# A change to a kernel

A Trainium2 kernel in raw Bass. Each change is traced through the code before it is run; then its result is given, and at the end why.

## The inputs

From the reference program:

~~~python
kernel_name = 'mk_adj_preln_d4_adj_r2_5a9217'
~~~

The reference program's inputs, by name, type and shape:

~~~text
x: float32 [2048, 128]
adj: float32 [2048, 2048]
L0_gnn_weight: float32 [128, 128]
L0_gnn_att_weight: float32 [4, 64]
L2_gnn_W: float32 [3, 128, 128]
L3_gnn_W: float32 [128, 128]
L3_gnn_a: float32 [1, 256]
~~~

## The kernel

This version passes the check below. Parts that the changes do not touch are left out, as marked.

~~~python
import math
import concourse.bass as bass
from concourse import mybir
from contextlib import ExitStack
F32 = mybir.dt.float32
F32R = mybir.dt.float32r
I32 = mybir.dt.int32
BF16 = mybir.dt.bfloat16
ALU = mybir.AluOpType
ACT = mybir.ActivationFunctionType
AX_X = mybir.AxisListType.X
P = 128
N = 2048
T = N // P
D = 128
H = 4
F = D // H
F1 = F + 1
HALF = N // 2
HT = T // 2
GT = 4
NG = T // GT
BANK = 512
PW = 3 * D + 2
PC = 3 * D + 1
WC = H * F1 + H
WP = D + 2 * H
PG = -(-T // 3)
CHUNKS = ((0, 6), (6, 13), (13, 16))
# ... lines 30 to 35 stand in the diff
TINY = 1.2e-38
KB = 1024
LOW = 1.25
def gnn_stack(nc, x, adj, w0, att0, w2, w3, a3, out):
    ctx = ExitStack()
    with ctx:
        def at(name, kb, shape, dt=F32):
            return nc.alloc_sbuf_tensor_at(name, shape, dt, offset=int((kb + LOW) * KB))
        def sem(name):
            return ctx.enter_context(nc.semaphore(name))
        A = at("A", 0, [P, T, N], BF16)
        ATr = at("ATr", 0, [P, T, HALF], F32R)
        AT = at("AT", 64, [P, T, N], BF16)
        X = at("X", 128, [P, T, D])
        WX = at("WX", 136, [P, T, WC])
        WH = WX[:, :, 0:H * F1].rearrange("p t (h f) -> p t h f", f=F1)
        B = 144.5
# ... lines 53 to 89 left out
        accs = [at(f"accs_{b}", B + 15.375 + 6.03125 * b, [P, GT, PC]) for b in range(2)]
        pcs2 = at("pcs2", 171.9375, [P, T, 2 * D], F32R)
        pcs = at("pcs", 187.9375, [P, T, PW], BF16)
        h1 = at("h1", B, [P, T, D])
        h2 = [at(f"h2_{b}", 200 + 2 * b, [P, GT, D]) for b in range(2)]
        Ar = [at(f"Ar_{b}", 8 * b, [P, T, P], F32R) for b in range(4)]
        pcs1 = at("pcs1", 32, [P, T, 2 * D], F32R)
# ... lines 97 to 99 left out
        hTs = [at(f"hTs_{b}", B + 64 + 2 * b, [P, BANK]) for b in range(2)]
# ... lines 101 to 106 left out
        zb = [at(f"zb_{b}", 168 + 4 * b, [P, HT, P]) for b in range(2)]
# ... lines 108 to 119 left out
        accs3 = [at(f"accs3_{b}", 152 + 6.03125 * b, [P, GT, PC]) for b in range(2)]
        pcs3 = at("pcs3", 176, [P, T, 2 * D], F32R)
# ... lines 122 to 191 left out
        bank = [ctx.enter_context(nc.psum_tensor(f"bank{i}", [P, BANK], F32)) for i in range(8)]
# ... lines 193 to 199 left out
        h_ready = sem("h_ready")
# ... lines 201 to 275 left out
        pieces_ready = sem("pieces_ready")
        ar_even = sem("ar_even")
        ar_odd = sem("ar_odd")
        mm_bank = sem("mm_bank")
        mm_copied = sem("mm_copied")
        shift_ready = sem("shift_ready")
        h1_ready = sem("h1_ready")
        acc_used = sem("acc_used")
# ... lines 284 to 306 left out
        CREDIT = {uv_free: 2, p_free: 2, oT_ready: 4, o_turned: 2, o_kept: 2, at_copied[0]: 2, at_copied[1]: 2, mm_copied: 2,
                  some_ready: 2, gathered: 2, w_copied: 2, e_copied: 2, pc_ready: 4,
                  g3_used: 2, e3_copied: 2, num3_bank: 8, acc_used: 2, t_ready: 4, att3_ready: 8, att3_used: 8, un3_kept: 2,
# ... lines 310 to 312 left out
        def choose(engine, layer, by_slots, over_all):
            first = layer == 0
            engine.wait_ge(choice, 2 if first else 3)
            flag = engine.alloc_register(f"dense_{layer}_" + str(engine.engine).split(".")[-1])
            engine.reg_load(flag, (dense if first else dense3)[0:1, 0:1])
# ... lines 318 to 321 left out
        def sweep(engine, tile_step):
            for it in range(2):
                tile_step(it, it)
            with engine.Fori(1, HT - 1) as g:
# ... lines 326 to 331 left out
        def rounds(engine, lead, follow):
# ... lines 333 to 336 left out
            with engine.Fori(0, T // 4 - 1) as g:
# ... lines 338 to 343 left out
        def steps(engine, lead, follow, turn=None):
            lead(0, 0, 0)
            for half in range(2):
                s0 = T * half
                with engine.Fori(0, HT - 1) as g:
                    for b in range(2):
                        lead(s0 + 2 * g + b + 1, 2 * g + b + 1, (b + 1) % 2)
                        follow(s0 + 2 * g + b, 2 * g + b, b, half)
                lead(s0 + T - 1, T - 1, 1)
                follow(s0 + T - 2, T - 2, 0, half)
                if half == 0:
                    if turn is not None:
                        turn()
                    lead(T, 0, 0)
                follow(s0 + T - 1, T - 1, 1, half)
        block = ctx.enter_context(nc.Block())
        @block.sync
        def _(sp):
            sp.dma_start(X[:, :, :], x.rearrange("(t p) f -> p t f", p=P)).then_inc(x_loaded, 16)
            def load(it, b):
                sp.dma_start(a32[b][:, :], adj[bass.ds(it * P, P), :]).then_inc(a_loaded[b], 16)
            for b in range(4):
                load(b, b)
            with sp.Fori(1, NG) as g:
# ... lines 368 to 373 left out
            def by_slots():
# ... lines 375 to 383 left out
                for b in range(2):
                    sp.wait_ge(g_kept[b], 16 * HT)
                    sp.wait_ge(a_kept[b], 16 * HT)
# ... lines 387 to 390 left out
                sp.wait_ge(acc_used, 2 * NG + 2)
# ... lines 392 to 427 left out
        def _(pool):
# ... lines 429 to 441 left out
            def rstd_of(layer):
                for q in range(NG):
                    ts = slice(GT * q, GT * q + GT)
                    pool.wait_ge(var_ready, NG * layer + q + 1)
                    nc.gpsimd.tensor_tensor(rstd[:, ts], var[:, ts], power[:, ts], ALU.pow).then_inc(rstd_ready, 1)
            def diagonal(dst, col, n):
# ... lines 448 to 451 left out
                nc.gpsimd.tensor_tensor(dst[:, :].rearrange("p (t q) -> p t q", q=P),
                                        ident[:, :].unsqueeze(1).to_broadcast([P, 4, P]),
                                        col.unsqueeze(2).to_broadcast([P, 4, P]), ALU.mult).then_inc(diag_ready, 1)
            rstd_of(0)
# ... lines 456 to 460 left out
            for q in range(4):
# ... lines 462 to 468 left out
                for k, (dst, x0, x1) in enumerate((
# ... lines 470 to 473 left out
                    if x1 is None:
                        step = nc.gpsimd.tensor_copy(dst, x0)
                    else:
                        step = nc.gpsimd.tensor_tensor(dst, x0, x1, ALU.subtract)
# ... lines 478 to 480 left out
            def over_all():
# ... lines 482 to 485 left out
                with pool.Fori(0, 2) as g:
                    for e in range(2):
                        h = 2 * g + e
                        pool.wait_ge(oT_ready, 4 * g + 2 * e + 2)
                        nc.gpsimd.tensor_copy(whc[e][:, :, :], WH[:, :, bass.ds(h, 1), :].rearrange("p t o f -> p t (o f)")).then_inc(cur_ready, 1)
                        nc.gpsimd.tensor_copy(cc[e][:, :], c1col[:, bass.ds(h, 1), :].rearrange("p o t -> p (o t)")).then_inc(cur_ready, 1)
                        nc.gpsimd.tensor_copy(cc2[e][:, :], c2col[:, bass.ds(h, 1), :].rearrange("p o t -> p (o t)")).then_inc(cur_ready, 1)
                        for half in range(2):
                            for k in range(4):
                                col = (pmcol, p2col)[k // 2]
                                t0 = HT * half + 4 * (k % 2)
                                diagonal(diag[k % 2], col[:, bass.ds(h, 1), t0:t0 + 4].rearrange("p o t -> p (o t)"),
                                         16 + 16 * g + 8 * e + 4 * half + k)
                pool.wait_ge(bc_bank, 48)
            def by_slots():
                for b in range(4):
                    nc.gpsimd.memset(zc[b][0:HP, NC - 1, :, :], 0.0).then_inc(zc_zero, 1)
                pool.sem_inc(diag_ready, 48)
                pool.wait_ge(zc_zero, 4)
            choose(pool, 0, by_slots, over_all)
            def rstd_group(layer, q):
                ts = slice(GT * q, GT * q + GT)
                pool.wait_ge(var_ready, NG * layer + q + 1)
                nc.gpsimd.tensor_tensor(rstd[:, ts], var[:, ts], power[:, ts], ALU.pow).then_inc(rstd_ready, 1)
            def even_tile(t, done):
# ... lines 511 to 523 stand in the diff
            rstd_group(3, NG - 1)
            for q in range(NG):
                t_diagonal(q)
            def over_all3():
                n0 = 52
                pool.wait_ge(logits_ready, 2)
                for b in range(2):
                    pool.wait_ge(g3_loaded[b], 16)
                    pool.wait_ge(a3_loaded[b], 16)
                pool.wait_ge(qt_ready, NG)
                pool.wait_ge(bc_bank, n0)
                pool.wait_ge(bc_copied, n0)
                for k in range(8):
                    diagonal(diag3[k % 2], (c3, r3)[k // 4][:, 4 * (k % 4):4 * (k % 4) + 4], n0 + k)
                pool.wait_ge(bc_bank, n0 + 8)
                pool.wait_ge(bc_copied, n0 + 8)
                def z_step(jt, s=None):
                    for q in range(2):
                        if s is not None:
# ... lines 543 to 545 left out
                        nc.gpsimd.tensor_tensor(zb[q][:, :, :],
                                                cB3[:, bass.ds(jt * P, P)].unsqueeze(1).to_broadcast([P, HT, P]),
                                                r3[:, HT * q:HT * q + HT].unsqueeze(2).to_broadcast([P, HT, P]),
                                                ALU.add).then_inc(z_ready, 1)
                def lo_step(s, jt, b):
                    for q in range(2):
                        pool.wait_ge(den_ready, 2 * s + q + 1)
                        qs = slice(HT * q, HT * q + HT)
# ... lines 554 to 560 left out
                def att_step(s, jt, b, half):
# ... lines 562 to 570 left out
            for t in range(0, T, 2):
                even_tile(t, 3 * T + max(0, t - 3))
        @block.scalar
        def _(act):
# ... lines 575 to 581 left out
            def convert(it):
                act.wait_ge(a_loaded[it % 4], 16 * (it // 4) + 16)
                nc.scalar.copy(A[:, it, :], a32[it % 4][:, :]).then_inc(a_ready, 1)
            def second_half(it):
                act.wait_ge(at_bank[1], it + 1)
                nc.scalar.copy(AT[:, HT:T, P * it:P * it + P],
                               bankb[2 * (it % 2) + 1][:, :].rearrange("p (j i) -> p j i", j=HT)).then_inc(at_copied[1], 1)
            def turned(q):
                act.wait_ge(hT_banks, q + 1)
                nc.scalar.copy(hT0[:, q * BANK:(q + 1) * BANK], bank[4 + q % 2][:, :]).then_inc(hT_ready, 1)
            convert(0)
            convert(1)
            turned(0)
            turned(1)
            convert(2)
            turned(2)
            turned(3)
# ... lines 599 to 611 left out
            def over_all():
                act.wait_ge(tau_stored, 16)
                for n in range(16):
                    act.wait_ge(bc_bank, n + 1)
                    nc.scalar.copy(cB[n // 4][:, (n % 4) * BANK:(n % 4 + 1) * BANK], bank[4 + n % 2][:, :]).then_inc(bc_copied, 1)
                with act.Fori(0, 2) as g:
                    for e in range(2):
                        for half in range(2):
                            u = 4 * g + 2 * e + half
                            for k in range(4):
                                n = 16 + 4 * u + k
                                lo = HALF * half + BANK * (k % 2)
                                act.wait_ge(bc_bank, n + 1)
                                nc.scalar.copy((pmB, p2B)[k // 2][:, lo:lo + BANK], bank[4 + k % 2][:, :]).then_inc(bc_copied, 1)
                            act.wait_ge(bc_copied, 16 + 4 * u + 4)
                            act.wait_ge(cur_ready, 6 * g + 3 * e + 3)
                            hs = slice(HALF * half, HALF * half + HALF)
# ... lines 629 to 634 left out
                            nc.scalar.copy(oT[half][:, 0:BANK], bank[2 * half][0:F1, :])
                            nc.scalar.copy(oT[half][:, BANK:HALF], bank[2 * half + 1][0:F1, :]).then_inc(oT_ready, 1)
# ... lines 637 to 644 left out
            def slot_copies(it, b):
                act.wait_ge(gathered, it + 3)
                act.wait_ge(pc_used, it + 1)
                nc.scalar.copy(wc[b][:, :, :].rearrange("p c w -> p (c w)"), bank[b % 2][:, 0:NC * WC]).then_inc(w_copied, 1)
# ... lines 649 to 651 left out
                nc.scalar.copy(ATc[b % 2][:, :, :].rearrange("p c i -> p (c i)"),
                               bank[2 + b % 2][:, 0:NC * P]).then_inc(e_copied, 1)
            def copy_output(it):
                act.wait_ge(pc_used, it + 5)
                if not isinstance(it, int):
                    apart(act)
                nc.scalar.copy(Oc[:, bass.ds(it, 1), :, :].rearrange("p o h f -> p (o h f)"),
                               bank[7][:, 0:H * F1]).then_inc(oc_copied, 1)
            def previous_output(it, b):
                if isinstance(it, int) and it == T - 1:
                    for k in range(2):
                        act.wait_ge(g_kept[k], 16 * HT)
                    for q in range(NG - 1):
                        relu(q)
                if not isinstance(it, int) or it > 0:
                    copy_output(it - 1)
            def by_slots():
                rounds(act, slot_copies, previous_output)
                copy_output(T - 1)
                for b in range(2):
# ... lines 672 to 705 stand in the diff
                        turned(q - 1)
                    if turned is not None and q >= 2:
                        projected(q - 2)
                if turned is not None:
                    projected(NG - 2)
                    turned(NG - 1)
                    projected(NG - 1)
            def turned_group(dst, use):
                def run(q):
                    act.wait_ge(hT_banks, 4 * use + q + 1)
                    if q >= 2:
                        act.wait_ge(proj_banks, GT * (q - 1) if use == 1 else T + 2 * q - 2)
                    nc.scalar.copy(dst[q % 2][:, :], bank[2 + q % 2][:, :]).then_inc(hT_ready, 1)
                return run
            def projected2(q):
                for t in range(GT * q, GT * q + GT):
                    act.wait_ge(proj_banks, t + 1)
                    nc.scalar.copy(ys[:, t, :], bank[4 + t % 4][:, 0:3 * D]).then_inc(proj_ready, 1)
            def projected3(q):
                act.wait_ge(proj_banks, T + 2 * q + 1)
                nc.scalar.copy(XW[:, GT * q:GT * q + 3, :].rearrange("p t f -> p (t f)"), bank[4][:, 0:3 * (D + 2)])
                nc.scalar.copy(XW[:, GT * q + 3, :], bank[7][:, 0:D + 2]).then_inc(proj_ready, 1)
                act.wait_ge(proj_ready, T + q + 1)
                ts = slice(GT * q, GT * q + GT)
                nc.scalar.activation(q3[:, ts].unsqueeze(2), XW[:, ts, D:D + 1], ACT.Exp, scale=0.99).then_inc(q3_ready, 1)
                act.wait_ge(proj_banks, T + 2 * q + 2)
                js = slice(q * BANK, q * BANK + BANK)
                half, k = HP * (q % 2), BANK * (q // 2)
# ... lines 734 to 740 stand in the diff
            for q in range(NG):
                act.wait_ge(bc_bank, 48 + q + 1)
                nc.scalar.copy(tB3[:, q * BANK:q * BANK + BANK], bank[6 - 4 * (q % 2)][:, :]).then_inc(bc_copied, 1)
            def broadcast_copies(n0):
                act.wait_ge(bc_copied, n0)
                for k in range(8):
                    act.wait_ge(bc_bank, n0 + k + 1)
                    nc.scalar.copy((cB3, rB3)[k // 4][:, (k % 4) * BANK:(k % 4 + 1) * BANK], bank[4 + k % 2][:, :]).then_inc(bc_copied, 1)
                act.wait_ge(bc_copied, n0 + 8)
            def over_all3():
                for b in range(2):
                    act.wait_ge(g3_loaded[b], 16)
                    act.wait_ge(a3_loaded[b], 16)
                broadcast_copies(52)
                def den_step(s, jt, b):
                    act.wait_ge(num_bank, 2 * s + 2)
                    for q in range(2):
# ... lines 758 to 761 left out
                        nc.scalar.copy(den_hi[b][:, HT * q:HT * q + HT, :], z).then_inc(den_ready, 1)
                def dT_step(s, jt, b, half):
                    for c in range(2):
                        act.wait_ge(att_ready, 2 * s + c + 1)
                        apart(act)
                        lo = HALF * half + BANK * c
                        nc.scalar.activation(dT[c][:, :], rB3[:, lo:lo + BANK], ACT.Exp, bias=c3[:, bass.ds(jt, 1)])
                        nc.scalar.activation(dv[c][:, :], rB3[:, lo:lo + BANK], ACT.Exp, bias=c3s[:, bass.ds(jt, 1)],
                                             scale=0.01).then_inc(dT_ready, 1)
                    act.wait_ge(att_free, s + 1)
                    nc.scalar.copy(xwc[b][:, :], XW[:, bass.ds(jt, 1), 0:D].rearrange("p o f -> p (o f)")).then_inc(xw_cur, 1)
                steps(act, den_step, dT_step)
                for q in range(4):
                    act.wait_ge(u_bank, q + 1)
                    nc.scalar.copy(uT[:, q * BANK:(q + 1) * BANK], bank[4 + q][:, :]).then_inc(uT_ready, 1)
                for q in range(4):
                    act.wait_ge(u_turned, q + 1)
                    nc.scalar.copy(Un[:, 4 * q:4 * q + 4, :].rearrange("p t f -> p (t f)"), bank[q][:, :]).then_inc(un_ready, 1)
# ... lines 780 to 786 left out
            def keep3(it, b):
# ... lines 788 to 790 left out
                nc.scalar.activation(Un[:, bass.ds(it, 1), :].rearrange("p o f -> p (o f)"), bank[6 + b][:, 0:D], ACT.Copy,
                                     scale=um3[:, bass.ds(it, 1)]).then_inc(un3_kept, 1)
# ... lines 793 to 805 left out
        def _(pe):
# ... lines 807 to 812 left out
            def turn_tile(it):
                pe.wait_ge(a_ready, it + 1)
                for grp in range(2):
                    pe.wait_ge(at_copied[grp], it + 1)
                    for k in range(HT):
                        jt = HT * grp + k
                        last = nc.tensor.transpose(bankb[2 * (it % 2) + grp][:, P * k:P * k + P],
                                                   A[:, it, P * jt:P * jt + P], identb[:, :])
                    last.then_inc(at_bank[grp], 1)
                pe.wait_ge(some_ready, it + 1)
                for jt in range(T):
                    last = nc.tensor.matmul(bank[6 + it % 2][:, jt:jt + 1], A[:, it, P * jt:P * jt + P], onesb[:, 0:1],
                                            start=True, stop=True)
                last.then_inc(edge_bank, 1)
            def turn_h(q):
                pe.wait_ge(h_ready, q + 1)
# ... lines 829 to 886 left out
            for first, end in CHUNKS:
                for jt in range(first, end - 1):
                    nc.tensor.matmul(ranks[:, :, jt + 1:end], onesb[:, :],
                                     some[:, :, jt:jt + 1].to_broadcast([P, T, end - 1 - jt]), start=False, stop=False)
# ... lines 891 to 897 left out
            def over_all():
                for n in range(16):
                    broadcast(diag, n, n % 2)
                with pe.Fori(0, 2) as g:
                    for e in range(2):
                        for half in range(2):
                            u = 4 * g + 2 * e + half
# ... lines 905 to 908 left out
                            for jt in range(T):
                                pe.wait_ge(p_ready, T * u + jt + 1)
                                for c in range(2):
                                    last = nc.tensor.matmul(bank[2 * half + c][0:F1, :], whc[e][:, jt, :],
# ... lines 913 to 917 left out
                            for t in range(HT):
                                last = nc.tensor.matmul(bank[6 + half][:, F1 * t:F1 * t + F1], oT[half][:, P * t:P * t + P],
                                                        ident[0:F1, 0:F1], start=True, stop=True)
                            last.then_inc(o_turned, 1)
            def gather(it, b):
# ... lines 923 to 925 left out
                for c, (first, end) in enumerate(CHUNKS):
                    for jt in range(first, end):
                        for k in range(3):
                            nc.tensor.matmul(bank[b % 2][:, WC * c:WC * c + WC], G[b % 2][:, jt, :], whp[:, jt, k, :],
                                             start=jt == first and k == 0, stop=jt == end - 1 and k == 2)
                        last = nc.tensor.matmul(bank[2 + b % 2][:, P * c:P * c + P], G[b % 2][:, jt, :],
                                                AT[:, jt, bass.ds(it * P, P)], start=jt == first, stop=jt == end - 1)
                last.then_inc(gathered, 1)
            def prepare(it, b):
                if not isinstance(it, int) or it < T - 1:
                    gather(it + 1, (b + 1) % 4)
            def slot_output(it, b):
                pe.wait_ge(pc_ready, it + 5)
                pe.wait_ge(w_copied, it + 3)
                if not isinstance(it, int) or it > 0:
                    pe.wait_ge(oc_copied, it)
                for h in range(H):
                    for c in range(NC):
                        last = nc.tensor.matmul(bank[7][:, F1 * h:F1 * h + F1], zc[b][:, c, h, :],
                                                wc[b][:, c, F1 * h:F1 * h + F1], start=c == 0, stop=c == NC - 1)
                last.then_inc(pc_used, 1)
            def by_slots():
                pe.wait_ge(pieces0_ready, 25)
                pe.wait_ge(zc_zero, 4)
                gather(0, 0)
# ... lines 951 to 990 stand in the diff
                    project(NG - 1)
            def turn_group(layer, use):
                def run(q):
                    pe.wait_ge(h_ready, NG * layer + q + 1)
                    if q >= 2:
                        pe.wait_ge(hT_ready, 4 * use + q - 1)
                    for k in range(GT):
                        last = nc.tensor.transpose(bank[2 + q % 2][:, P * k:P * k + P], (h2, h3)[use - 1][q % 2][:, k, :], ident[:, :])
                    last.then_inc(hT_banks, 1)
                return run
            def project2(q):
                pe.wait_ge(hT_ready, 4 + q + 1)
                for t in range(GT * q, GT * q + GT):
                    if t >= 4:
                        pe.wait_ge(proj_ready, t - 3)
                    k = t % GT
                    nc.tensor.matmul(bank[4 + t % 4][:, 0:3 * D], hTs[q % 2][:, P * k:P * k + P],
                                     W2[:, :, :].rearrange("p k o -> p (k o)"), start=True, stop=True).then_inc(proj_banks, 1)
            def project3(q):
                pe.wait_ge(hT_ready, 8 + q + 1)
                pe.wait_ge(proj_ready, T + q)
                for k in range(GT):
                    last = nc.tensor.matmul(bank[4 + 3 * (k // 3)][:, (D + 2) * (k % 3):(D + 2) * (k % 3) + D + 2],
                                            hTs3[q % 2][:, P * k:P * k + P], W3[:, :], start=True, stop=True)
# ... lines 1015 to 1025 stand in the diff
            def t_row(q):
                pe.wait_ge(diag_ready, 48 + q + 1)
                if q >= 2:
                    pe.wait_ge(bc_copied, 48 + q - 1)
                nc.tensor.matmul(bank[6 - 4 * (q % 2)][:, :], ones[:, :], diag3[q % 2][:, :], start=True,
                                 stop=True).then_inc(bc_bank, 1)
            t_row(0)
            t_row(1)
            pe.wait_ge(qt_ready, NG)
            def over_all3():
                t_row(2)
                t_row(3)
                pe.wait_ge(bc_copied, 52)
                for k in range(8):
                    broadcast(diag3, 52 + k, k % 2)
                pe.wait_ge(bc_copied, 60)
                for c in range(4):
                    last = nc.tensor.matmul(bank[4 + c][:, :], zeros[:, :], zeros[:, 0:1].to_broadcast([P, BANK]),
                                            start=True, stop=False)
                def num_step(s, jt, b):
                    pe.wait_ge(lo_ready, 2 * s + 2)
                    pe.wait_ge(num_free, 2 * s + 2)
                    for kt in range(T):
                        if isinstance(s, int) and s % T == 0:
                            pe.wait_ge(atr_ready, s + kt + 1)
                        for part, den in enumerate((den_hi, den_lo)):
                            for c in range(2):
                                last = nc.tensor.matmul(bank[2 * b + c][:, :], den[b][:, kt, :],
                                                        ATr[:, kt, BANK * c:BANK * c + BANK],
                                                        start=kt == 0 and part == 0, stop=kt == T - 1 and part == 1)
                                if kt == T - 1 and part == 1:
                                    last.then_inc(num_bank, 1)
                def u_step(s, jt, b, half):
                    pe.wait_ge(xw_cur, s + 1)
                    for c in range(2):
                        pe.wait_ge(att_ready, 2 * s + c + 3)
                        last = nc.tensor.matmul(bank[4 + 2 * half + c][:, :], xwc[b][:, :], mx[c][:, :], start=False,
# ... lines 1063 to 1075 left out
            def gather3(it, b):
                pe.wait_ge(g3_loaded[b], 8 * (it - b) + 16)
                pe.wait_ge(e3_copied, it + 1)
                for c, (first, end) in enumerate(CHUNKS):
                    for jt in range(first, end):
                        last = nc.tensor.matmul(bank[4 + b][:, 6 * c:6 * c + 6], G3[b][:, jt, :],
                                                rp[:, jt, :, :].rearrange("p w k -> p (w k)"),
                                                start=jt == first, stop=jt == end - 1)
                last.then_inc(g3_used, 1)
            def num3(it, b, p):
                pe.wait_ge(a3_loaded[b], 8 * (it - b) + 16)
                for part in range(NC - 1):
                    pe.wait_ge(denc_ready, 3 * it + part + 1)
                    for c in (2 * p, 2 * p + 1):
                        pe.wait_ge(t_ready, 4 * it + c + 1)
                        for k in range(4):
                            j0 = P * (4 * c + k)
                            nc.tensor.matmul(bank[c][:, P * k:P * k + P], denc[b][:, part, j0:j0 + P],
                                             ATc3[b][:, part, :], start=k == 0 and part == 0, stop=False,
                                             skip_group_check=True)
                pe.wait_ge(denc_ready, 3 * it + 3)
                for k in range(4):
                    j0 = BANK * p + P * k
                    for c in (2 * p, 2 * p + 1):
                        rows = slice(HP * (c % 2), HP * (c % 2) + HP)
                        last = nc.tensor.matmul(bank[c][:, P * k:P * k + P], denw[b][rows, j0:j0 + P],
                                                ATc3[b][rows, NC - 1, :], start=False, stop=k == 3, skip_group_check=True)
# ... lines 1103 to 1111 left out
                last.then_inc(att3_used, 1)
            def tile3(it, b):
                for p in range(2):
                    num3(it, b, p)
                    if within(it, -1):
                        u3(it - 1, 1 - b, 2 * p)
                        u3(it - 1, 1 - b, 2 * p + 1)
                if within(it, 2):
                    gather3(it + 2, b)
            def by_slots3():
                pe.wait_ge(rp_ready, 8)
                gather3(0, 0)
                t_row(2)
                gather3(1, 1)
                t_row(3)
                pe.wait_ge(bc_copied, 52)
                sweep(pe, tile3)
# ... lines 1129 to 1135 stand in the diff
            def then(instruction):
                done[0] += 1
                instruction.then_inc(vec, 1)
                dve.wait_ge(vec, done[0])
            def counted(by_slots, over_all):
                before, after = done[0], []
                def run(part):
                    done[0] = before
                    part()
                    after.append(done[0])
                    if done[0] < after[0]:
                        dve.sem_inc(vec, after[0] - done[0])
                    done[0] = after[0]
                return lambda: run(by_slots), lambda: run(over_all)
            def group(q):
                return slice(GT * q, GT * q + GT)
            def moments(q):
# ... lines 1153 to 1160 left out
            def normal(layer, q, dst):
                dve.wait_ge(rstd_ready, NG * layer + q + 1)
                for t in range(GT * q, GT * q + GT):
                    last = nc.vector.tensor_scalar(dst[:, t, :], X[:, t, :], mv[:, t, 0:1], rstd[:, t:t + 1],
                                                   ALU.subtract, ALU.mult)
                then(last)
                then(nc.vector.tensor_scalar(dst[:, group(q), :], dst[:, group(q), :], 0.0, None, ALU.max))
                dve.sem_inc(h_ready, 1)
            def split(src, dst, q, tmp):
                d = dst[:, group(q), :]
# ... lines 1171 to 1174 left out
                dve.sem_inc(pieces_ready, 1)
            def split_wide(src, dst, q):
                hi = dst[:, group(q), 0:D]
                then(nc.vector.tensor_copy(hi, src))
                then(nc.vector.tensor_tensor(dst[:, group(q), D:2 * D], src, hi.bitcast(F32), ALU.subtract))
                dve.sem_inc(pieces_ready, 1)
            def join_wide(src, q, dst):
                then(nc.vector.tensor_tensor(dst[:, :, :], src[q % 2][:, :, D:2 * D], src[q % 2][:, :, 0:D], ALU.add))
                dve.sem_inc(acc_used, 1)
            def normal_group(layer, use, q, ring):
# ... lines 1185 to 1193 left out
                dve.sem_inc(h_ready, 1)
            def join(src, number, q, dst):
                a = src[q % 2]
                then(nc.vector.tensor_tensor(dst[:, :, :], a[:, :, 2 * D:3 * D], a[:, :, D:2 * D], ALU.add))
                then(nc.vector.tensor_tensor(dst[:, :, :], dst[:, :, :], a[:, :, 0:D], ALU.add))
                dve.sem_inc(acc_used, 1)
# ... lines 1200 to 1203 left out
            def first_half(it):
                dve.wait_ge(at_bank[0], it + 1)
                nc.vector.tensor_copy(AT[:, 0:HT, P * it:P * it + P],
                                      bankb[2 * (it % 2)][:, :].rearrange("p (j i) -> p j i", j=HT)
# ... lines 1208 to 1305 left out
            def shift(q):
# ... lines 1307 to 1309 left out
                dve.sem_inc(h_ready, 1)
            def first_splits():
                then(nc.vector.memset(pcs[:, :, 3 * D:PW], 1.0))
                for q in range(NG - 1):
                    dve.wait_ge(h1_ready, q + 1)
                    split(h1[:, group(q), :], pcs, q, rest)
            def over_all():
# ... lines 1317 to 1321 left out
                for it in range(T):
                    for h in range(H):
                        then(nc.vector.tensor_tensor_reduce(out=junk[:, :], in0=A[:, it, :], in1=cB[h][:, :], scale=1.0,
# ... lines 1325 to 1341 left out
                with dve.Fori(0, 2) as g:
                    for e in range(2):
                        for half in range(2):
                            u = 4 * g + 2 * e + half
                            for jt in range(T):
# ... lines 1347 to 1352 left out
                                nc.vector.tensor_tensor(pb[b][:, :], ub[b][:, :], AT[:, jt, HALF * half:HALF * half + HALF],
# ... lines 1354 to 1357 left out
                            nc.vector.tensor_copy(O[:, HT * half:HT * half + HT, bass.ds(2 * g + e, 1), :].rearrange("p t o f -> p t (o f)"),
                                                  bank[6 + half][:, 0:HT * F1].rearrange("p (t f) -> p t f", f=F1)
# ... lines 1360 to 1390 left out
            def by_slots():
# ... lines 1392 to 1405 left out
                for b in range(2):
                    dve.wait_ge(g_kept[b], 16 * HT)
                    dve.wait_ge(a_kept[b], 16 * HT)
# ... lines 1409 to 1412 left out
            one_hot(0, 0)
            one_hot(1, 1)
            choose(dve, 0, *counted(by_slots, over_all))
            shift(NG - 1)
            dve.wait_ge(h1_ready, NG)
            split(h1[:, group(NG - 1), :], pcs, NG - 1, rest)
            def layer1(q):
                dve.wait_ge(mm_copied, GT * q + GT + 2)
                gq = group(q)
                dg = accs[q % 2][:, :, 3 * D:PC].rearrange("p t o -> p (t o)")
                then(nc.vector.tensor_scalar(inv[:, gq], dg, 0.0, None, ALU.is_equal))
                then(nc.vector.tensor_tensor(deg[:, gq], dg, inv[:, gq], ALU.add))
                then(nc.vector.reciprocal(deg[:, gq], deg[:, gq]))
                then(nc.vector.tensor_scalar(inv[:, gq], dg, 0.0, None, ALU.not_equal))
                then(nc.vector.tensor_tensor(inv[:, gq], inv[:, gq], deg[:, gq], ALU.mult))
                join(accs, 0, q, sg)
                then(nc.vector.tensor_tensor(sg[:, :, :], sg[:, :, :], inv[:, gq].unsqueeze(2).to_broadcast([P, GT, D]),
# ... lines 1430 to 1445 stand in the diff
                then(nc.vector.scalar_tensor_tensor(sg[:, :, :], sg[:, :, :], 2.0, ys[:, group(q), D:2 * D], ALU.mult,
                                                    ALU.add))
                split_wide(sg[:, :, :], pcs1, q)
            def layer2(q):
                dve.wait_ge(mm_copied, 2 * T + GT * q + GT + 2)
                join_wide(accs2, q, sg3)
                then(nc.vector.tensor_tensor(sg3[:, :, :], sg3[:, :, :], ys[:, group(q), 0:D], ALU.add))
                then(nc.vector.tensor_tensor(X[:, group(q), :], X[:, group(q), :], sg3[:, :, :], ALU.add))
                moments(q)
                normal_group(3, 2, q, h3)
            nc.vector.tensor_copy(last3[:, :, 0:1], zeros[:, 0:NC].unsqueeze(2)).then_inc(rp_ready, 1)
            nc.vector.tensor_copy(last3[:, :, 1:2], ident[:, P - 1:P].to_broadcast([P, NC]).unsqueeze(2)).then_inc(rp_ready, 1)
            dve.wait_ge(rp_ready, 2)
            def scaled(q0, q1):
                dve.wait_ge(proj_ready, T + q1)
                ts = slice(GT * q0, GT * q1)
                part = 1.0 / (1 << HALVINGS)
# ... lines 1463 to 1500 left out
            def over_all3():
                def narrow(half, tiles):
                    for kt in tiles:
                        nc.vector.tensor_copy(ATr[:, kt, :], AT[:, kt, HALF * half:HALF * half + HALF]).then_inc(atr_ready, 1)
# ... lines 1505 to 1510 left out
                def rec_step(s, jt, b, half):
# ... lines 1512 to 1528 left out
                for q in range(NG - 1):
                    split_wide(Un[:, group(q), :], pcs3, q)
            def edges3(it, b):
                dve.wait_ge(g3_used, it + 3)
                pieces = bank[4 + b][:, 0:6 * NC].rearrange("p (c w k) -> p c w k", w=2, k=3)
# ... lines 1534 to 1536 left out
                nc.vector.tensor_tensor(ul, last3[:, :, :].unsqueeze(3), pieces[:, :, :, 2:3], ALU.add).then_inc(rc_seq, 1)
                dve.wait_ge(rc_seq, 3 * it + 1)
                nc.vector.tensor_tensor(ul, ul, pieces[:, :, :, 1:2], ALU.add).then_inc(rc_seq, 1)
                dve.wait_ge(rc_seq, 3 * it + 2)
                nc.vector.tensor_tensor(ul, ul, pieces[:, :, :, 0:1], ALU.add).then_inc(rc_seq, 1)
# ... lines 1542 to 1549 left out
            def own3(it, b):
# ... lines 1551 to 1554 left out
                nc.vector.tensor_tensor(dTc[b][:, :, :],
                                        tB3[:, bass.ds(it * P, P)].unsqueeze(1).to_broadcast([P, T, P]),
# ... lines 1557 to 1574 left out
            def tile3(it, b):
                for c in range(4):
# ... lines 1577 to 1587 left out
                    if not within(it, 1) and c < NG - 1:
                        if c == 0:
                            dve.wait_ge(un3_kept, GT * (NG - 1) + 2)
                        split_wide(Un[:, group(c), :], pcs3, c)
# ... lines 1592 to 1605 left out
            split_wide(Un[:, group(NG - 1), :], pcs3, NG - 1)
            for q in range(NG):
                dve.wait_ge(mm_copied, 3 * T + GT * q + GT + 2)
# ... lines 1609 to 1627 left out
~~~

## The check

Each version is built for the chip and then run in the instruction-level simulator with its race detector on. The run must end, and the outputs must be finite and agree with the reference within bounds. A version can fail by a data race, a semaphore race, a deadlock, NaN or inf, wrong values, a read of memory that it has not written, or a refusal by the build. The simulator fills memory that was never written with NaN and refuses most reads of bytes that still belong to an earlier tile. The race detector takes semaphore waits and drains, with what follows from them, as order. Queue order serves between TensorE's matmuls and transposes, except in the row-tile case below; on another engine it does not order a compute instruction's write after an earlier compute instruction's read, whatever the distance. It also counts as data races, when nothing orders them, two engines on one PSUM bank and 32-partition quadrant, reads included; two matmuls from different row tiles of one tiling mode into one bank and quadrant; and two Pool instructions in which different Q7 cores both read or both write the same 16 partitions, the cores being counted from each operand's start partition. A wait on an engine's compute instruction covers its earlier compute instructions. Most reads of SBUF or PSUM bytes last written under another tensor's name are refused, padding included.

## Change 1, to the kernel above

~~~diff
--- before.py
+++ after.py
@@ -30,6 +30,9 @@
 HP = P // 2
 JW = CHUNKS[2][0]
 NC = len(CHUNKS)
+EARLY = T - GT
+AHEAD = 6
+WIDE = (None, (0, 1, 2), (1, 6, 0), (0, 1, 2))
 EPS = 1e-5
 TAYLOR = 11
 HALVINGS = 3
@@ -511,13 +514,20 @@
                 pool.wait_ge(mm_bank, done)
                 nc.gpsimd.tensor_copy(Ar[t % 4][:, :, :], AT[:, :, t * P:t * P + P]).then_inc(ar_even, 1)
             rstd_of(1)
-            rstd_of(2)
-            for t in range(0, T, 2):
-                even_tile(t, T + max(0, t - 3))
+            for q in range(NG - 1):
+                rstd_group(2, q)
+            for t in (0, 2):
+                even_tile(t, T)
+            rstd_group(2, NG - 1)
+            pool.wait_ge(h_ready, 3 * NG)
+            for t in range(4, T, 2):
+                even_tile(t, T + t - 3)
             for t in range(0, T, 2):
                 even_tile(t, 2 * T + t - 3)
-                if t % 4 == 2 and t >= 6:
-                    rstd_group(3, t // 4 - 1)
+                if t in (2 * GT, 3 * GT):
+                    rstd_group(3, t // GT - 2)
+                    pool.wait_ge(h_ready, 3 * NG + t // GT - 1)
+            rstd_group(3, NG - 2)
             def t_diagonal(q):
                 pool.wait_ge(exp3_ready, q + 1)
                 diagonal(diag3[q % 2], t3[:, slice(GT * q, GT * q + GT)], 48 + q)
@@ -672,34 +682,38 @@
                     act.wait_ge(a_kept[b], 16 * HT)
                 act.sem_inc(bc_copied, 48)
             choose(act, 0, by_slots, over_all)
-            def products(dst, number, columns, turned=None, projected=None):
-                for q in range(NG):
-                    act.wait_ge(acc_used, NG * number + q + 1)
-                    with act.Fori(0, GT // 2) as g:
-                        for b in range(2):
-                            act.wait_ge(mm_bank, T * number + GT * q + 2 * g + b + 1)
-                            nc.scalar.copy(dst[q % 2][:, bass.ds(2 * g + b, 1), 0:columns].rearrange("p o n -> p (o n)"),
-                                           bank[b][:, 0:columns]).then_inc(mm_copied, 1)
-                    if turned is not None and q >= 1:
-                        turned(q - 1)
-                    if turned is not None and q >= 2:
-                        projected(q - 2)
-                if turned is not None:
-                    projected(NG - 2)
-                    turned(NG - 1)
-                    projected(NG - 1)
+            def first_products(turned, projected):
+                for t in range(T):
+                    q = t // GT
+                    if t % GT == 0:
+                        act.wait_ge(acc_used, q + 1)
+                    act.wait_ge(mm_bank, t + 1)
+                    nc.scalar.copy(accs[q % 2][:, t % GT, 0:PC],
+                                   bank[t if t < AHEAD else (t - AHEAD) % 2][:, 0:PC]).then_inc(mm_copied, 1)
+                    if t == 2 * GT - 1:
+                        turned(0)
+                    if t == 3 * GT - 1:
+                        turned(1)
+                        projected(0)
+                turned(2)
+                projected(1)
+                projected(2)
+                odd_tile(1, T)
+                turned(NG - 1)
+                projected(NG - 1)
             def odd_tile(t, done):
                 act.wait_ge(mm_bank, done)
                 nc.scalar.copy(Ar[t % 4][:, :, :], AT[:, :, t * P:t * P + P]).then_inc(ar_odd, 1)
             def wide_products(dst, number, turned=None, projected=None):
                 for t in (1, 3):
-                    odd_tile(t, T * number + (0 if number != 2 else t - 3))
+                    if number != 1 or t == 3:
+                        odd_tile(t, T * number + (0 if number != 2 else t - 3))
                 for q in range(NG):
                     act.wait_ge(acc_used, NG * number + q + 1)
                     for k in range(GT):
                         t = GT * q + k
                         act.wait_ge(mm_bank, T * number + t + 1)
-                        nc.scalar.copy(dst[q % 2][:, k, 0:2 * D], bank[t % 2][:, 0:2 * D]).then_inc(mm_copied, 1)
+                        nc.scalar.copy(dst[q % 2][:, k, 0:2 * D], bank[WIDE[number][t % 3]][:, 0:2 * D]).then_inc(mm_copied, 1)
                         if k % 2 == 1 and t + 4 < T:
                             odd_tile(t + 4, T * number + t + 1)
                     if turned is not None and q >= 1:
@@ -734,7 +748,7 @@
                 nc.scalar.activation(qBw[half:half + HP, k:k + BANK], bank[5][half:half + HP, :], ACT.Exp, scale=0.99)
                 nc.scalar.activation(qB3[:, js], bank[5][:, :], ACT.Exp, scale=0.99).then_inc(qt_ready, 1)
             relu(NG - 1)
-            products(accs, 0, PC, turned_group(hTs, 1), projected2)
+            first_products(turned_group(hTs, 1), projected2)
             wide_products(accs, 1)
             nc.scalar.preload_act_table_set("natural_log_exp_and_others")
             wide_products(accs2, 2, turned_group(hTs3, 2), projected3)
@@ -951,40 +965,51 @@
                 rounds(pe, prepare, slot_output)
                 pe.sem_inc(bc_bank, 48)
             choose(pe, 0, by_slots, over_all)
-            def product(adjacency, pieces, number, columns, turn=None, project=None):
+            def first_part(t, b, first, end):
+                for kt in range(first, end):
+                    last = nc.tensor.matmul(bank[b][:, 0:PC], A[:, kt, t * P:t * P + P], pcs[:, kt, 0:PC],
+                                            start=kt == 0, stop=kt == T - 1)
+                return last
+            def first_product(turn, project):
+                pe.wait_ge(pieces_ready, NG - 1)
+                for t in range(AHEAD):
+                    first_part(t, t, 0, EARLY)
+                pe.wait_ge(pieces_ready, NG)
+                for t in range(AHEAD):
+                    first_part(t, t, EARLY, T).then_inc(mm_bank, 1)
+                for t in range(AHEAD, T):
+                    pe.wait_ge(mm_copied, t - 3 if t < AHEAD + 2 else t + 1)
+                    first_part(t, (t - AHEAD) % 2, 0, T).then_inc(mm_bank, 1)
+                    if t == 2 * GT - 1:
+                        turn(0)
+                    if t == 3 * GT - 1:
+                        turn(1)
+                        project(0)
+                turn(2)
+                project(1)
+                project(2)
+            def wide_part(pieces, number, t, first, end):
+                for kt in range(first, end):
+                    last = nc.tensor.matmul(bank[WIDE[number][t % 3]][:, 0:2 * D], Ar[t % 4][:, kt, :], pieces[:, kt, :],
+                                            start=kt == 0, stop=kt == T - 1)
+                return last
+            def tile_waits(number, t):
+                pe.wait_ge((ar_even, ar_odd)[t % 2], HT * (number - 1) + t // 2 + 1)
+                if t >= 3:
+                    pe.wait_ge(mm_copied, T * number + t)
+                else:
+                    pe.wait_ge(mm_copied, T * number + (2 if number != 2 else t))
+            def wide_rest(pieces, number, begun, turn=None, project=None):
                 pe.wait_ge(pieces_ready, NG * number + NG)
-                for q in range(NG):
-                    with pe.Fori(0, GT // 2) as g:
-                        for b in range(2):
-                            pe.wait_ge(mm_copied, T * number + GT * q + 2 * g + b + 1)
-                            for kt in range(T):
-                                last = nc.tensor.matmul(bank[b][:, 0:columns],
-                                                        adjacency[:, kt, bass.ds((GT * q + 2 * g + b) * P, P)],
-                                                        pieces[:, kt, 0:columns], start=kt == 0, stop=kt == T - 1)
-                            last.then_inc(mm_bank, 1)
-                    if turn is not None and q >= 1:
-                        turn(q - 1)
-                    if turn is not None and q >= 2:
-                        project(q - 2)
-                if turn is not None:
-                    project(NG - 2)
-                    turn(NG - 1)
-                    project(NG - 1)
-            def wide_product(pieces, number, turn=None, project=None):
-                pe.wait_ge(pieces_ready, NG * number + NG)
-                for q in range(NG):
-                    for k in range(GT):
-                        t = GT * q + k
-                        pe.wait_ge((ar_even, ar_odd)[t % 2], HT * (number - 1) + t // 2 + 1)
-                        pe.wait_ge(mm_copied, T * number + t + 1)
-                        for kt in range(T):
-                            last = nc.tensor.matmul(bank[t % 2][:, 0:2 * D], Ar[t % 4][:, kt, :], pieces[:, kt, :],
-                                                    start=kt == 0, stop=kt == T - 1)
-                        last.then_inc(mm_bank, 1)
-                    if turn is not None and q >= 1:
-                        turn(q - 1)
-                    if turn is not None and q >= 2:
-                        project(q - 2)
+                for t in range(begun):
+                    wide_part(pieces, number, t, EARLY, T).then_inc(mm_bank, 1)
+                for t in range(begun, T):
+                    tile_waits(number, t)
+                    wide_part(pieces, number, t, 0, T).then_inc(mm_bank, 1)
+                    if turn is not None and t in (2 * GT - 1, 3 * GT - 1, T - 1):
+                        turn(t // GT - 1)
+                    if turn is not None and t in (3 * GT - 1, T - 1):
+                        project(t // GT - 2)
                 if turn is not None:
                     project(NG - 2)
                     turn(NG - 1)
@@ -1015,11 +1040,26 @@
                 last.then_inc(proj_banks, 1)
                 pe.wait_ge(qt_ready, q)
                 nc.tensor.matmul(bank[5][:, :], a3B[:, 0, :], hTs3[q % 2][:, :], start=True, stop=True).then_inc(proj_banks, 1)
-            product(A, pcs, 0, PC, turn_group(2, 1), project2)
-            wide_product(pcs2, 1)
+            turn2 = turn_group(2, 1)
+            first_product(turn2, project2)
+            for t in (0, 2):
+                tile_waits(1, t)
+                for q in range(NG - 1):
+                    pe.wait_ge(pieces_ready, NG + q + 1)
+                    wide_part(pcs2, 1, t, GT * q, GT * q + GT)
+            turn2(NG - 1)
+            tile_waits(1, 1)
+            wide_part(pcs2, 1, 1, 0, GT)
+            project2(NG - 1)
+            wide_part(pcs2, 1, 1, GT, EARLY)
+            wide_rest(pcs2, 1, 3)
+            pe.wait_ge(pieces_ready, 2 * NG + NG - 1)
+            for t in range(3):
+                tile_waits(2, t)
+                wide_part(pcs1, 2, t, 0, EARLY)
             pe.wait_ge(proj_ready, T)
             pe.wait_ge(w3_ready, 1)
-            wide_product(pcs1, 2, turn_group(3, 2), project3)
+            wide_rest(pcs1, 2, 3, turn_group(3, 2), project3)
             pe.wait_ge(proj_ready, T + NG)
             pe.wait_ge(over_ready, 2)
             nc.tensor.matmul(bank[7][:, 0:1], ones[:, :], over3[:, :], start=True, stop=True).then_inc(over_bank, 1)
@@ -1129,7 +1169,7 @@
                 for c in range(4):
                     u3(T - 1, 1, c)
             choose(pe, 3, by_slots3, over_all3)
-            wide_product(pcs3, 3)
+            wide_rest(pcs3, 3, 0)
         @block.vector
         def _(dve):
             done = [0]
@@ -1430,16 +1470,18 @@
                                              ALU.mult))
                 then(nc.vector.tensor_tensor(X[:, gq, :], X[:, gq, :], sg[:, :, :], ALU.add))
                 moments(q)
+                if q == NG - 1:
+                    first_pieces(q - 1)
                 normal_group(2, 1, q, h2)
             def first_pieces(q):
                 dve.wait_ge(proj_ready, GT * q + GT)
                 split_wide(ys[:, group(q), 2 * D:3 * D], pcs2, q)
-            for q in range(NG):
+            for q in range(NG - 1):
                 layer1(q)
-                if q >= 2:
-                    first_pieces(q - 2)
-            for q in range(NG - 2, NG):
+            for q in range(NG - 2):
                 first_pieces(q)
+            layer1(NG - 1)
+            first_pieces(NG - 1)
             for q in range(NG):
                 dve.wait_ge(mm_copied, T + GT * q + GT + 2)
                 join_wide(accs, q, sg)
~~~

### Trace

1. The diff, hunk by hunk.
- Constants: `EARLY = 12`, `AHEAD = 6`, `WIDE` gives three banks per wide product.
- Pool: `rstd_of(2)` becomes `rstd_group(2, q)` calls around `even_tile(0/2)`; new waits on `h_ready`; `rstd_group(3, ·)` moves.
- Scalar: `products` becomes unrolled `first_products`; `odd_tile(1, T)` moves into it; `wide_products` reads `bank[WIDE[number][t % 3]]`.
- TensorE: `first_product` (banks 0 to 5, then 0/1), `wide_part`, `tile_waits`, `wide_rest`; products 1 and 2 start on partial pieces.
- TensorE tail: `wide_rest(pcs3, 3, 0)`.
- Vector: `first_pieces(2)` goes inside `layer1(3)`; `first_pieces(1)` moves ahead of `layer1(3)`.

2. Names. `rstd_group` is defined before its new use. `layer1` calls `first_pieces` and `first_products` calls `odd_tile`; both are bound before those calls run. The operand forms are plain slices: a 385-column fp32 output fits 512 columns, and the wide outputs are 256.

3. Does product 0 start too early on its data? `pe.wait_ge(pieces_ready, NG - 1)` is 3; `first_splits` gives 3 increments, each after `then`, with the ones column set first by `memset(pcs[:, :, 3 * D:PW], 1.0)`. Parts 0 to 11 read groups 0 to 2. Parts 12 to 15 follow `pieces_ready` 4. The data is there.

4. Are banks 0 to 5 free at that moment? On the slot path TensorE has passed `slot_output(15)`, whose `w_copied` wait is 18 = credit 2 + 16, so banks 0/1 are copied. Banks 2/3 are copied by Scalar in `slot_copies`; `pc_ready` 20 with credit 4 means all 16 tiles' slot products, and the relus behind `h1_ready` stand in `previous_output(T - 1)`, which follows the last `slot_copies` if `rounds` leads before it follows. Its body is left out, but the lead and follow arguments fit. Bank 7 is not touched yet. On the dense path Scalar's copies of banks 0 to 5 precede the relus that feed `h1_ready`, then `pieces_ready`. Vector's bank-6 read does not concern banks 0 to 5. No conflict appears in the printed lines.

5. Product 0 reuse. `mm_copied` starts at 2; after tile k it is k+3. Tile 6 (bank 0) waits 3, so tile 0 is copied; tile 7 (bank 1) waits 4, tile 1; tile 8 (bank 0) waits 9, tile 6; tile 15 (bank 1) waits 16, tile 13. Scalar reads `bank[t if t < AHEAD else (t - AHEAD) % 2]`, the same map.

6. `turn(0)` after tile 7 writes bank 2, yet TensorE has waited only for `mm_copied` 4, and tile 2's copy makes 5. Race? `turn_group` waits `h_ready` 9, raised after `layer1(0)`, which waits `mm_copied` 6, tiles 0 to 3. The chain orders it. `turn(1)` (bank 3) and `project(0)` (banks 4 to 7) follow tile 11's wait of 12, tiles 0 to 9. Bank 7's last `copy_output` precedes `turned(0)` on Scalar, and `project2(0)` waits `hT_ready` 5.

7. Does product 0 hang? Scalar copies 0 to 7, then waits for `turn(0)`; that needs `layer1(0)` and `rstd_group(2, 0)`, which Pool runs before any `even_tile`. After tile 11, `turn(1)` needs `h_ready` 10 (copies to tile 7, `rstd_group(2, 1)`). After tile 15, `turn(2)` needs copies to 11 and `rstd_group(2, 2)`. `project(1)` needs `hT_ready` 6 and `proj_ready` 1 to 4; `project(2)` needs 7 and 5 to 8, given by `projected(1)`. Scalar's order turned(2), projected(1), projected(2) meets these. It runs through.

8. The accumulators. `acc_used` starts at 2; tile 8 waits 3, the join of group 0, and tile 12 waits 4. Vector reads the degree column before `join`. Closed.

9. Product 1's start. `Ar` (0 to 32 KiB) lies over `A`; `even_tile(0, T)`, `even_tile(2, T)` and `odd_tile(1, T)` wait `mm_bank` 16, the end of all reads of `A` by product 0. `tile_waits(1, t)` wants `mm_copied` 18, all of product 0 copied. Tile 0 takes bank 0, tile 2 bank 2, tile 1 bank 1. Is bank 2 still holding `turn(2)`? `project2(2)` already waited `hT_ready` 7, so it was copied. While those groups stay open, `turn2(3)` writes bank 3 and `project2(3)` banks 4 to 7. The Trainium skill's PSUM page says a first matmul's clear covers its own bank only, so no open partial sum is lost.

10. Cycle through `first_pieces(2)`? TensorE needs `pieces_ready` 7 before `turn2(3)`. `layer1(3)` waits `mm_copied` 18, raises `var_ready` in `moments(3)`, then `first_pieces(2)` waits `proj_ready` 12 from `projected(2)`, which Scalar runs before `odd_tile(1, T)` and `turned(3)`. Placed inside `layer1(3)` before `normal_group`, it does not need `h_ready` 12, so no cycle. Pool gives `rstd_group(2, 3)` after two copies that wait only for `mm_bank` 16. Then `h_ready` 12, `turn2(3)`, `turned(3)`, `project2(3)` (`proj_ready` 9 to 12), `projected(3)`, `first_pieces(3)`, `pieces_ready` 8.

11. Product 1's remainder. The three finishing parts raise `mm_bank` 17, 18, 19 in tile order. Tile 3 (bank 0) waits `mm_copied` 19, tile 0; tile 15 waits 31, tile 12, bank 0. Pool's `even_tile(4, 17)` frees `Ar[0]` after tile 0, and `odd_tile(5, 18)` frees `Ar[1]` after tile 1. `ar_odd` still counts one per odd tile: 1 before, 3 inside `wide_products`. Scalar's group 0 needs `acc_used` 5, joins 0 to 2.

12. Product 2's start. `pieces_ready` 11 needs joins to group 2, copies to tile 11. Product 1's tiles 13, 14, 15 hold banks 1, 2, 0. Tile 0 (bank 1) waits 32: tile 13 copied, 2+16+14. Tile 1 (bank 6) waits 33; `projected2`'s bank-6 read precedes on Scalar. Tile 2 (bank 0) waits 34, tile 15. Is `Ar` overwritten early? `even_tile(0, 29)` follows tile 12, `even_tile(2, 31)` tile 14, `odd_tile(1, 30)` tile 13, `odd_tile(3, 32)` tile 15. `pcs1` at 32 to 48 KiB lies clear of `Ar`.

13. Product 2's remainder. Banks 1, 6, 0 stay apart from turns in 2/3 and `project3` in 4, 5, 7. Bank 2's product 1 tile was copied long before `turn(0)`. Tile 3 waits 35, tile 0. Pool at t = 8 has issued `even_tile(8)`, then waits `var_ready` 13 (copies to tile 3) and `h_ready` 13; TensorE's `turn(0)` after tile 7 needs just that. At t = 12 the waits are 14 (copies to tile 7), which `turn(1)` after tile 11 needs; `even_tile(12)` waits 41, tile 8. `rstd_group(3, 2)` then serves `turn(2)` after tile 15. Scalar's turned/projected calls keep the same pairing. No cycle.

14. After product 2, `t_row(0)` writes bank 6, last held by tile 13. Before it stands `pe.wait_ge(proj_ready, T + NG)`, raised by Scalar after all those copies. Closed.

15. Product 3 now uses bank 2 as well. `pieces_ready` 16 follows `split_wide` of `Un`, written by Scalar after its bank copies (dense path), or after the last `u3` results that rest on banks 0 to 3 (slot path). `tile_waits(3, 0..2)` want 50 = 2 + 48, all earlier copies; tile 3 waits 51. Scalar reads `WIDE[3]`.

16. Semaphores. The new Pool waits on `h_ready` are thresholds on a count raised in order by Vector alone; `mm_bank` and `mm_copied` totals per product stay 16. No ambiguous wait is visible.

17. Weighing. No fault was found. The riskiest new access is `turn(0)` into bank 2, closed by `dve.wait_ge(mm_copied, GT * q + GT + 2)` through `h_ready`; next are the early writes of banks 2 to 5, whose order rests partly on left-out lines. The forecast is that the version passes.

Verdict before the run: it passes the check (chance of passing: 86 in 100).

### Result

The version passed the check. It also gave the right result on a Trainium2 chip.

## Why change 1 passed

A near version failed with a data race:

~~~text
PsumBankConflict: PSUM bank conflict (core 0): Activation READ(bank0) and the earlier PE WRITE(bank0) both use PSUM bank 0, partitions 0-31, and nothing orders them: the earlier instruction is PE instruction #2136 and engine Activation is only synchronized with PE instructions through #2128.
Prior Instruction I-5394 :  PE Matmult out=[dt.float32@bank0_set+256:[[512, 128], [1, 256]]] in=[dt.float32r@pcs2_113_set+3840:[[4096, 128], [1, 256]], dt.float32r@Ar_2_120_set+1920:[[2048, 128], [1, 128]]] start_tensor_calc=False stop_tensor_calc=True tile_size=(128, 128) tile_position=(0, 0)  update:S[mm_bank]++1
[cut]
~~~

From that version to this one:

~~~diff
--- before.py
+++ after.py
@@ -33,4 +33,5 @@
 EARLY = T - GT
 AHEAD = 6
+WIDE = (None, (0, 1, 2), (1, 6, 0), (0, 1, 2))
 EPS = 1e-5
 TAYLOR = 11
@@ -713,6 +714,5 @@
                         t = GT * q + k
                         act.wait_ge(mm_bank, T * number + t + 1)
-                        half = 2 * D * (t // 2 % 2)
-                        nc.scalar.copy(dst[q % 2][:, k, 0:2 * D], bank[t % 2][:, half:half + 2 * D]).then_inc(mm_copied, 1)
+                        nc.scalar.copy(dst[q % 2][:, k, 0:2 * D], bank[WIDE[number][t % 3]][:, 0:2 * D]).then_inc(mm_copied, 1)
                         if k % 2 == 1 and t + 4 < T:
                             odd_tile(t + 4, T * number + t + 1)
@@ -990,13 +990,14 @@
                 project(2)
             def wide_part(pieces, number, t, first, end):
-                half = 2 * D * (t // 2 % 2)
-                shared = t == 2 and number < 3
                 for kt in range(first, end):
-                    last = nc.tensor.matmul(bank[t % 2][:, half:half + 2 * D], Ar[t % 4][:, kt, :], pieces[:, kt, :],
-                                            start=kt == 0 and not shared, stop=kt == T - 1, skip_group_check=True)
+                    last = nc.tensor.matmul(bank[WIDE[number][t % 3]][:, 0:2 * D], Ar[t % 4][:, kt, :], pieces[:, kt, :],
+                                            start=kt == 0, stop=kt == T - 1)
                 return last
             def tile_waits(number, t):
                 pe.wait_ge((ar_even, ar_odd)[t % 2], HT * (number - 1) + t // 2 + 1)
-                pe.wait_ge(mm_copied, max(T * number + t - 1, T + 2))
+                if t >= 3:
+                    pe.wait_ge(mm_copied, T * number + t)
+                else:
+                    pe.wait_ge(mm_copied, T * number + (2 if number != 2 else t))
             def wide_rest(pieces, number, begun, turn=None, project=None):
                 pe.wait_ge(pieces_ready, NG * number + NG)
~~~

The tightest place is product 1's early start. `wide_rest(pcs2, 1, 3)` finishes tiles 0, 1 and 2 with no `mm_copied` wait between them, so Scalar may copy tile 0 while TensorE still writes tile 2. `WIDE[1] = (0, 1, 2)` gives the three tiles banks 0, 1 and 2. Bank 0 is next used by tile 3, which waits `mm_copied` 19; the count is 18 after product 0, and tile 0's copy makes it 19.

The near version put tile 2 in the other half of bank 0: `bank[t % 2]` with `half = 2 * D * (t // 2 % 2)`. Its message fits: a write at `bank0_set+256` from `Ar_2` and `pcs2`, at offset 3840, which is kt 15. Instructions #2128 and #2136 lie 8 apart, two finishing parts of 4 matmuls, so they are very likely the ends of tiles 0 and 2. Activation had waited for `mm_bank` 17 only, then read bank 0.

The rule is by bank and quadrant, not by address. The check states it, the message applies it, and the Trainium skill's PSUM page states it for the chip: disjoint columns of one bank still collide. The kernel before the change began no tile early; its tile 2 waited for `mm_copied` 19. The near version on a chip: not run.

The trace in hindsight. The forecast was right. Steps 9 and 11 decided it: tiles 0, 1 and 2 of product 1 sit in banks 0, 1 and 2, their finishing parts need no copy between them, and tile 3 waits for 19. Step 17 ranked `turn(0)` into bank 2 as riskiest; the near run shows that the shared bank among begun tiles was the place that broke, and steps 9 and 11 had closed it.

Step 4 rested partly on the left-out body of `rounds`, and step 3 on the partly left-out `split`. The pass settles in the simulator, for the path that was run, the doubt about early writes to banks 2 to 5.

To carry over. When several accumulations are begun before the first is copied out, and another engine may copy one while TensorE still writes another, check that no two open tiles share a PSUM bank and quadrant, even in disjoint columns. Then check that each bank's next tile waits for the copy of its last one.
